# A change to a kernel

A Trainium2 kernel in raw Bass. Each change is traced through the code before it is run; then its result is given, and at the end why.

## The inputs

From the reference program:

~~~python
kernel_name = 'mk_prb_d1_jaxref_r8_d39e0a'
_drawn_inputs = setup_inputs
def setup_inputs(seed: int=0):
    np.random.seed(seed)
    _w = jnp.asarray
    def _L0_attn_setup():
        import jax, jax.numpy as jnp
        import numpy as np
        NUM_BUCKETS = 63
        def _rp_bucket(N):
            rel = jnp.arange(N)[None, :] - jnp.arange(N)[:, None]
            half = NUM_BUCKETS // 2
            return (jnp.clip(rel, -half, half) + half).astype(jnp.int32)
        key = jax.random.key(seed)
        ks = jax.random.split(key, 7)
        B, N, C, H = (4, 128, 128, 16)
        hd = C // H
        g = lambda k, shp, sc: jax.random.normal(k, shp, jnp.float32) * sc
        return {'x': g(ks[0], (B, N, C), 1.0), 'w_qkv': g(ks[1], (3 * C, C), C ** (-0.5)), 'w_proj': g(ks[2], (C, C), C ** (-0.5)), 'b_proj': jnp.zeros((C,), jnp.float32), 'rpe_q_table': g(ks[3], (H, hd, NUM_BUCKETS), 0.02), 'rpe_k_table': g(ks[4], (H, hd, NUM_BUCKETS), 0.02), 'rpe_v_table': g(ks[5], (H, NUM_BUCKETS, hd), 0.02)}
    _L0_attn_in = _L0_attn_setup()
    def _L0_ffn_setup():
        import jax, jax.numpy as jnp
        import numpy as np
        E = 64
        K = 6
        CAP = 64
        ROUTE_SCALE = 1.0
        key = jax.random.key(seed)
        ks = jax.random.split(key, 9)
        B, S, D, I = (2, 128, 128, 88)
        SI = 2 * I
        s = 0.02
        return {'x': jax.random.normal(ks[0], (B, S, D), jnp.float32), 'gate_w': jax.random.normal(ks[1], (E, D), jnp.float32) * s, 'gate_b': jnp.zeros((E,), jnp.float32), 'w1': jax.random.normal(ks[2], (E, I, D), jnp.float32) * s, 'w2': jax.random.normal(ks[3], (E, D, I), jnp.float32) * s, 'w3': jax.random.normal(ks[4], (E, I, D), jnp.float32) * s, 'ws1': jax.random.normal(ks[5], (SI, D), jnp.float32) * s, 'ws2': jax.random.normal(ks[6], (D, SI), jnp.float32) * s, 'ws3': jax.random.normal(ks[7], (SI, D), jnp.float32) * s}
    _L0_ffn_in = _L0_ffn_setup()
    _d = {'L0_attn_x': _L0_attn_in['x'], 'L0_attn_w_qkv': _L0_attn_in['w_qkv'], 'L0_attn_w_proj': _L0_attn_in['w_proj'], 'L0_attn_b_proj': _L0_attn_in['b_proj'], 'L0_attn_rpe_q_table': _L0_attn_in['rpe_q_table'], 'L0_attn_rpe_k_table': _L0_attn_in['rpe_k_table'], 'L0_attn_rpe_v_table': _L0_attn_in['rpe_v_table'], 'L0_ffn_gate_w': _L0_ffn_in['gate_w'], 'L0_ffn_gate_b': _L0_ffn_in['gate_b'], 'L0_ffn_w1': _L0_ffn_in['w1'], 'L0_ffn_w2': _L0_ffn_in['w2'], 'L0_ffn_w3': _L0_ffn_in['w3'], 'L0_ffn_ws1': _L0_ffn_in['ws1'], 'L0_ffn_ws2': _L0_ffn_in['ws2'], 'L0_ffn_ws3': _L0_ffn_in['ws3']}
    _x0 = _d['L0_attn_x']
    _d['L0_attn_x'] = jax.random.normal(jax.random.fold_in(jax.random.key(seed), 1), (4, 1024, 128), dtype=_x0.dtype)
    del _x0
    return _d
def setup_inputs(seed=0):
    import zlib
    import numpy as np
    out = dict(_drawn_inputs(seed))
    spreads = {'L0_attn_b_proj': (0.0, 0.367), 'L0_ffn_gate_b': (0.0, 0.8)}
    factors = {'L0_attn_rpe_q_table': 39.96,
     'L0_attn_rpe_k_table': 64.0,
     'L0_attn_rpe_v_table': 16.493,
     'L0_ffn_gate_w': 8.0,
     'L0_ffn_w1': 8.0,
     'L0_ffn_w2': 8.0,
     'L0_ffn_w3': 8.0,
     'L0_ffn_ws1': 8.0,
     'L0_ffn_ws2': 8.0,
     'L0_ffn_ws3': 8.0}
    for name, (base, spread) in spreads.items():
        noise = np.random.default_rng([zlib.crc32(name.encode()), seed]).standard_normal(out[name].shape)
        drawn = base * np.exp(spread * noise) if base else spread * noise
        out[name] = jnp.asarray(drawn.astype(out[name].dtype))
    for name, factor in factors.items():
        out[name] = (out[name] * factor).astype(out[name].dtype)
    return out
~~~

## The kernel

This version passes the check below. Parts that the changes do not touch are left out, as marked.

~~~python
from contextlib import ExitStack
import concourse.bass as bass
from concourse import mybir
F32 = mybir.dt.float32
BF16 = mybir.dt.bfloat16
I32 = mybir.dt.int32
ALU = mybir.AluOpType
ACT = mybir.ActivationFunctionType
AX = mybir.AxisListType
P = 128
COMBOS = 6
K_PART = [0, 0, 1, 1, 0, 2]
Q_PART = [0, 1, 0, 1, 2, 0]
TILE = 32
WIN = 3 * TILE
SPAN = 6 * TILE
# ... lines 17 to 27 stand in the diff
BLOCK = 1024
PER_HEAD = 1007
# ... lines 30 to 32 left out
LAG = 6
RING = 5
BIG = 1.0e30
def wait(eng, sem, value):
    if not isinstance(value, int) or value > 0:
        eng.wait_ge(sem, value)
def span(lo, hi, half):
    lo, hi = max(lo, 512 * half), min(hi, 512 * half + 512)
    return (lo, hi) if lo < hi else None
# ... lines 42 to 50 left out
def program(nc, x, wqkvg, w_proj, b_proj, rk_far, rq_far, rk_dist, rq_dist, rv_rows, rv_far,
            gate_b, w13, w2, ws1, ws3, ws2, ident_c, tri_c, kconst_c, vmask_c, slot_c, out):
    B, N, C = x.shape
    T = B * N
    NB = T // P
    G = T // 512
    H = 16
    HD = C // H
    HEADS = B * H
    NJ = N // P
    E = gate_b.shape[1]
    I = w13.shape[3]
# ... lines 63 to 65 left out
    CAP = 64
# ... lines 67 to 69 left out
    with ctx:
        def sb(name, shape, dt=F32):
            return ctx.enter_context(nc.sbuf_tensor(name, shape, dt))
        def sem(name):
            return ctx.enter_context(nc.semaphore(name))
        def dram(name, shape, dt=F32):
            return nc.dram_tensor(name, shape, dt, kind="Internal").ap()
        q_stack = dram("q_stack", [H * HD, COMBOS, T], BF16)
        k_stack = dram("k_stack", [H * HD, COMBOS, T], BF16)
        q_far = dram("q_far", [H, 6, T], BF16)
        k_far = dram("k_far", [H, 6, T], BF16)
        zero_d = dram("zero_d", [3, N], BF16)
        tab_stack = dram("tab_stack", [H * HD, COMBOS, 2, P], BF16)
        dq_d = dram("dq_d", [P, DROW])
        toe_d = dram("toe_d", [H, REACH, HD])
        aj_d = dram("aj_d", [2, 3, P, N], BF16)
# ... lines 86 to 88 left out
        X = sb("X", [P, NB, C])
        XNA = sb("XNA", [P, NB, C])
        VR = sb("VR", [P, B, NJ, H, HD])
        TV = sb("TV", [P, H, VARS, HD])
# ... lines 93 to 107 stand in the diff
        ysel = sb("ysel", [P, 4, HD])
        ymask = sb("ymask", [P, 4])
        Oev = sb("Oev", [P, 2, 256])
        mx = sb("mx", [TILE, 3, TILE])
        mparts = sb("mparts", [TILE, 3, TILE], BF16)
        rden = sb("rden", [P, 4, 2])
        ident = sb("ident", [P, P])
# ... lines 115 to 122 left out
        KT = sb("KT", [P, CAP + T // 8])
# ... lines 124 to 157 left out
        QP.append(QP1)
        KP.append(KP1)
        CP.append(CP1)
        KF, fz = cut(PT, fz, [P, 512])
        EX, fz = cut(PT, fz, [P, 2, 512])
        Z, fz = cut(PT, fz, [P, 1024])
# ... lines 164 to 172 stand in the diff
        ws1_s, at = cut(WTf, at, [P, 2 * I])
        ws3_s, at = cut(WTf, at, [P, 2 * I])
        ws2_s, at = cut(WTf, at, [P, 2, C])
        bp_s, at = cut(WTf, at, [P, C])
        cqk, at = cut(WTf, at, [P, 2, 2 * H])
        st6, at = cut(WTf, at, [P, NB, 6])
        mean, at = cut(WTf, at, [P, NB])
# ... lines 180 to 215 left out
        PS = ctx.enter_context(nc.psum_tensor("PS", [P, 8, 512], F32))
# ... lines 217 to 220 left out
        psum_zeroed, pads_set = sem("psum_zeroed"), sem("pads_set")
# ... lines 222 to 225 left out
        xt_psum, xt_ready, qk_psum, qf_ready, kf_ready = (
            sem("xt_psum"), sem("xt_ready"), sem("qk_psum"), sem("qf_ready"), sem("kf_ready"))
# ... lines 228 to 240 left out
        stack_in = [sem(f"stack_in{r}") for r in range(RING)]
        keys_in = [sem(f"keys_in{r}") for r in range(RING)]
        wt_in = [sem(f"wt_in{r}") for r in range(3)]
        s1_ready, s1_read, s2_ready, s2_read = (
            sem("s1_ready"), sem("s1_read"), sem("s2_ready"), sem("s2_read"))
        top_ready, top_psum, top_read, mparts_ready, mrow_in = (
            sem("top_ready"), sem("top_psum"), sem("top_read"), sem("mparts_ready"), sem("mrow_in"))
        dq_psum, dq_copied, dq_out, dq_in = sem("dq_psum"), sem("dq_copied"), sem("dq_out"), sem("dq_in")
        aj_psum, aj_high, aj_copied, aj_mid, aj_parts, aj_out = (
            sem("aj_psum"), sem("aj_high"), sem("aj_copied"), sem("aj_mid"), sem("aj_parts"), sem("aj_out"))
# ... lines 251 to 277 left out
        def after(g, count, n=1):
# ... lines 279 to 293 left out
        def place(h):
            pair, r = divmod(h, 2 * H)
# ... lines 296 to 303 stand in the diff
        ROWS_OUT = 16 * (G + 4)
        block = ctx.enter_context(nc.Block())
        @block.sync
        def _(sp):
            def parts_out(dst, src, part, sem_):
                for n in range(0, COMBOS, 2):
# ... lines 310 to 313 left out
                    sp.dma_start(dst[:, n:n + 2, :], view).then_inc(sem_, 16)
            xv = x.rearrange("b (j p) c -> p (b j) c", p=P)
            for g in range(4):
                n = NB // 4
                sp.dma_start(X[:, n * g:n * g + n, :], xv[:, n * g:n * g + n, :]).then_inc(x_in, 16)
            for dst, src in ((tres[:, 0, :], rk_dist), (tres[:, 1, :], rq_dist), (ident[:, :], ident_c)):
                sp.dma_start(dst, src).then_inc(tabs_in, 16)
            for dst, src in ((wq_s, wqkvg), (ws1_s, ws1), (ws3_s, ws3), (wp[:, :], w_proj),
                             (cqk[:, 0, :], rk_far), (cqk[:, 1, :], rq_far)):
                sp.dma_start(dst, src).then_inc(w_in, 16)
            sp.dma_start(ws2_s[0:I], ws2.rearrange("c i d -> i c d")).then_inc(w_in, 16)
            sp.dma_start(rvr_s, rv_rows.rearrange("m h d -> m (h d)")).then_inc(w_in, 16)
            sp.dma_start(rev_s, rows(ident_c, 3, [[1, P], [1, P]])).then_inc(w_in, 16)
# ... lines 327 to 336 left out
            sp.dma_start(toe_d[:, 0:edge, :].rearrange("h m d -> h (m d)"), Z[0:H, 0:edge * HD]).then_inc(toe_out, 16)
            sp.dma_start(rows(toe_d, (edge + DIST) * HD, [[8 * HD, edge // 8], [REACH * HD, H], [1, 8 * HD]]),
                         dq_e[0:edge // 8, :].rearrange("p (h x) -> p h x", h=H)).then_inc(toe_out, 16)
            sp.dma_start(toe_d[:, edge:edge + DIST, :].rearrange("h m d -> m h d"),
                         Ym[0:DIST, 0:C].rearrange("p (h d) -> p h d", h=H)).then_inc(toe_out, 16)
            sp.dma_start(dq_d[:, 0:64], Z[:, 0:64]).then_inc(zeros_out, 16)
            sp.dma_start(dq_d[:, 64 + N:DROW], Z[:, 0:DROW - 64 - N]).then_inc(zeros_out, 16)
            sp.dma_start(zero_d, Z[0:3, 0:N // 2].bitcast(BF16)).then_inc(zeros_out, 16)
            def stores(g, p, k2):
                tok = bass.ds(g * 512, 512)
# ... lines 347 to 351 left out
                for m in range(2):
                    sp.dma_start(q_far[:, 3 * m:3 * m + 3, tok], CP[p][16 * m:16 * m + 16, :, :]).then_inc(stacks_out[p], 16)
                    sp.dma_start(k_far[:, 3 * m:3 * m + 3, tok], CP[p][32 + 16 * m:48 + 16 * m, :, :]).then_inc(stacks_out[p], 16)
            for g in range(G):
                stores(g, g % 2, g // 2)
            sp.wait_ge(zeros_out, ZEROS)
            for p in range(2):
# ... lines 359 to 384 stand in the diff
                if on(-1) and fresh(h - 1):
                    wait(sp, y_psum, h - 1)
                    own = toe_d[bass.ds(place(h - 1)[1], 1), 0:SPAN, :].rearrange("a v d -> a (v d)")
                    sp.dma_start(TOE[:, :, :].rearrange("p a b -> p (a b)"),
                                 rows(own, own.offset, [[HD, P], [1, SPAN * HD]])).then_inc(toe_in, 16)
                if on(3):
                    sp.wait_ge(dq_out, 16 * (h + 4))
                    wait(sp, aj_parts, 2 * h + 6)
# ... lines 393 to 401 stand in the diff
                if on(2):
# ... lines 403 to 411 stand in the diff
                    load_results((h - hm + 3) // 6)
                if 0 <= h < (T + P) // (2 * (C + E)):
# ... lines 414 to 424 left out
                                 LG[:, QB * q:QB * q + QB, :]).then_inc(rows_out, 16)
                if on(3):
# ... lines 427 to 433 stand in the diff
                    load_w13(sp, {13: 1, 16: 2}[h])
                    load_w2(sp, {13: 1, 16: 2}[h])
# ... lines 436 to 444 left out
                if on(4):
                    sp.wait_ge(dq_copied, h + 5)
                    wait(sp, dq_in, 16 * (h + 4))
                    sp.dma_start(dq_d[:, 64:64 + N], dq_e[:, :]).then_inc(dq_out, 16)
# ... lines 449 to 467 left out
            for r in range(RING):
                sp.wait_ge(stack_in[r], QUERIES * len(range(r, HEADS, RING)))
                sp.wait_ge(keys_in[r], KEYS * len(range(r, HEADS, RING)))
            sp.wait_ge(dq_out, 16 * HEADS)
            ov = out.rearrange("b (j p) c -> p (b j) c", p=P)
            for g in range(G):
                sp.wait_ge(pj_add, g + 1)
                sp.dma_start(ov[:, g * 4:g * 4 + 4, :], X[:, g * 4:g * 4 + 4, :]).then_inc(stored, 16)
            sp.wait_ge(stored, 16 * G)
        @block.gpsimd
# ... lines 478 to 484 stand in the diff
                pool.memset(Vst[:, J, :, :, :], 1.0)
            pool.memset(zcol[:, :], 0.0).then_inc(zcol_set, 1)
            pool.sem_inc(pads_set, 1)
# ... lines 488 to 490 left out
            def group(g, p, k2):
# ... lines 492 to 498 left out
                pool.tensor_tensor(KP[p][:, 2, :], KR, zero_row, ALU.add).then_inc(k_cut, 1)
                pool.wait_ge(c_half, g + 1)
                gstep(pool.tensor_tensor(CR[0:64, :], CR[0:64, :], CP[p][0:64, 1, :], ALU.subtract), 4)
                pool.tensor_tensor(CP[p][0:64, 2, :], CR[0:64, :], zero_row[0:64, :], ALU.add).then_inc(c_cut, 1)
# ... lines 503 to 513 left out
            def combine(n, half):
                pool.wait_ge(y_in[n // 8], 16)
                wait(pool, acc_added, 16 * (2 * n + half))
# ... lines 517 to 520 left out
            def window(h, part):
                pool.wait_ge(s2_read, SLOTS * h + 8 * part + 8)
# ... lines 523 to 526 left out
                pool.tensor_copy(WP[:, 4 * part:4 * part + 4, :], src).then_inc(win_in[part], 1)
            def iteration(i, c, peeled):
# ... lines 529 to 533 left out
                if 0 <= h - 1 < HEADS:
                    window(h - 1, 1)
                if 0 <= h + 3 < HEADS:
                    wait(pool, aj_out, 16 * (h + 3))
                    for part in range(2):
                        low = ajp[:, 1:3, 4 * part:4 * part + 4, 0:DIST]
                        r1 = dq_s[:, 512 * part:512 * part + 512].rearrange("p (a n) -> p a n", n=P)[:, :, 0:DIST]
                        pool.wait_ge(aj_copied, 2 * h + 7 + part)
                        pool.tensor_copy(low[:, 0], r1).then_inc(aj_mid, 1)
                        pool.wait_ge(aj_mid, 2 * h + 7 + part)
                        pool.tensor_tensor(low[:, 1], r1, low[:, 0], ALU.subtract).then_inc(aj_parts, 1)
                if 0 <= h - (hm - SETS + 1) < SETS - 1:
# ... lines 546 to 557 left out
                if m == tiles + 1:
                    pool.wait_ge(acc_in, 64)
                    for g in range(G):
                        pool.tensor_tensor(X[:, 4 * g:4 * g + 4, :], X[:, 4 * g:4 * g + 4, :], Y[:, 4 * g:4 * g + 4, :],
                                           ALU.add).then_inc(y_added, 1)
# ... lines 563 to 573 left out
        def _(pe):
            def mm(o, l, r, start=True, stop=True):
                return pe.matmul(o, l, r, start=start, stop=stop, skip_group_check=True)
# ... lines 577 to 595 left out
            def group(g, p, k2):
                XTp = XT[:, p, :]
                pe.wait_ge(xt_ready, g + 1)
                wait(pe, cf_ready, g)
                mm(PS[:, 1, :], wq_s[:, 0:C], XTp).then_inc(qk_psum, 1)
                wait(pe, vg_copied, g)
                for q in range(4):
                    ins = mm(PS[:, 3 + q // 2, (q % 2) * 192:(q % 2) * 192 + 192], XT[:, p, q * P:(q + 1) * P],
                             wq_s[:, 2 * C:3 * C + E], start=q % 2 == 0)
# ... lines 605 to 611 stand in the diff
                pe.wait_ge(kf_ready, g + 1)
                mm(PS[0:I, 2, :], ws3_s[:, I:2 * I], XTp).then_inc(sh_psum, 1)
# ... lines 614 to 616 left out
                mm(PS[0:32, 1, :], cqk[:, 0, :], QF)
                mm(PS[32:64, 1, :], cqk[:, 1, :], KF).then_inc(c_psum, 1)
# ... lines 619 to 630 left out
            def keys_by_expert(q):
                pe.wait_ge(key_ready, q + 1)
                for a in range(4):
                    ins = pe.transpose(PS[:, 7, a * P:(a + 1) * P], RB[:, 2 * a:2 * a + 2, :].rearrange("p a e -> p (a e)"), ident[:, :])
                ins.then_inc(key_psum, 1)
            def lists_by_slot():
                pe.wait_ge(lists_ready, 1)
                for k in range(2):
# ... lines 639 to 688 stand in the diff
                if J == 0:
                    pe.wait_ge(v_ready, h + 1)
                    wait(pe, o_copied, h - 1)
                own = []
# ... lines 693 to 710 left out
            def near(h):
                own = [[(8 + 8 * q + a, 0) for a in range(8)] for q in range(4)]
# ... lines 713 to 726 left out
            def project(groups, heads):
# ... lines 728 to 733 left out
                pe.wait_ge(s2_read, SLOTS * HEADS)
# ... lines 735 to 743 left out
            def iteration(i, c, peeled):
                h = 4 * i + c
                on = lambda n: (not peeled) or 0 <= c + n < HEADS
                q_r, j_r = routing(h)
                for s in range(SLOTS):
# ... lines 749 to 752 left out
                        lists_by_slot()
                    if s == 4 and h == LISTS + 1:
# ... lines 755 to 762 stand in the diff
                        pe.transpose(PS[0:TILE, 6, 0:P], top[:, :], ident[:, :]).then_inc(top_psum, 1)
                    if s == 11 and on(4):
                        r = (h + 4) % RING
                        pe.wait_ge(stack_in[r], QUERIES * ((h + 4) // RING + 1))
                        misc_free(h, (top_read, h + 1), (on_ready, h - 1), (aj_copied, h + 4, 2))
# ... lines 768 to 777 stand in the diff
                        for a in range(2):
                            ins = pe.transpose(MISC[:, a * P:a * P + P], Oev[:, c % 2, a * P:a * P + P], ident[:, :])
                        ins.then_inc(fin_psum, 1)
                    if s == 5 and on(3):
                        r = (h + 3) % RING
                        misc_free(h, (top_read, h + 1), (dq_copied, h + 4))
                        pe.wait_ge(dq_in, 16 * (h + 4))
                        pe.wait_ge(keys_in[r], KEYS * ((h + 3) // RING + 1))
# ... lines 786 to 798 stand in the diff
                        misc_free(h, (top_read, h + 1), (on_ready, h - 1), (aj_copied, h + 4, 2), (dq_copied, h + 5))
                        pe.wait_ge(toe_in, 16 * sum(fresh(k) for k in range(h)))
                        for part in range(2):
                            pe.wait_ge(win_in[part], h)
# ... lines 803 to 823 left out
            pe.wait_ge(s1_read, SLOTS * (hm + 1))
            pe.wait_ge(s2_read, SLOTS * hm - LAG)
# ... lines 826 to 832 left out
            def hidden(e):
# ... lines 834 to 837 left out
                for m in range(4):
                    for w in range(2):
                        half, a = m // 2, m % 2
# ... lines 841 to 847 left out
            for e in range(QUADS):
# ... lines 849 to 857 left out
                for m in range(4):
                    half, a = m // 2, m % 2
# ... lines 860 to 867 left out
        def _(act):
# ... lines 869 to 874 left out
            def group(g, p, k2):
                act.wait_ge(qk_psum, 2 * g + 1)
# ... lines 877 to 910 left out
            def exps(i, c, u):
                h = 4 * i + c
                act.wait_ge(s2_ready, SLOTS * h + u + 1)
                J, half = u // 2, u % 2
                if isinstance(h, int) and h == 0 and u == 0:
                    act.wait_ge(pt_free, 1)
                if half == 0:
                    wait(act, pv_done, NJ * (h - 1) + J + 1)
                    wait(act, win_in[J // 4], h)
                act.activation(PT[:, TILE + N * J + 512 * half:TILE + N * J + 512 * half + 512],
                               PS[:, 2 + u % 2, :], ACT.Exp).then_inc(s2_read, 1)
            def project(groups):
                for g in groups:
                    act.wait_ge(pj_T, g + 1)
                    wait(act, pj_y, g - 1)
                    act.activation(CT[:, g % 2, :].rearrange("p (t q x) -> p q t x", q=4, x=TILE),
                                   PS[:, g % 2, :].rearrange("p (q t x) -> p q t x", q=4, x=TILE), ACT.Copy).then_inc(pj_Tc, 1)
            def iteration(i, c, peeled):
                h = 4 * i + c
                on = lambda n: (not peeled) or 0 <= c + n < HEADS
                for s in range(SLOTS):
# ... lines 932 to 937 left out
                    if s in (5, 6) and on(3):
                        part = s - 5
                        act.wait_ge(aj_psum, 2 * h + 7 + part)
# ... lines 941 to 985 left out
        def _(dve):
            n = [0]
            def step(ins):
# ... lines 989 to 995 stand in the diff
            ins.then_inc(bn_done, 1)
            dve.wait_ge(bn_done, 1)
            step(dve.tensor_copy(tmpn[:, 0, :], st6[:, :, 1]))
            step(dve.tensor_tensor(mean, tmpn[:, 0, :], st6[:, :, 4], ALU.add))
# ... lines 1000 to 1015 left out
            def shared_add(g):
                dve.wait_ge(z_psum, g + 1)
                dve.tensor_tensor(X[:, bass.ds(g * 4, 4), :], X[:, bass.ds(g * 4, 4), :],
                                  PS[:, 0, :].rearrange("p (q c) -> p q c", q=4), ALU.add).then_inc(z_added, 1)
# ... lines 1020 to 1064 left out
            dve.tensor_copy(identb[:, :], ident[:, :])
            step(dve.tensor_tensor(cqk[:, :, H:2 * H], cqk[:, :, H:2 * H], cqk[:, :, 0:H], ALU.subtract))
            dve.tensor_scalar(cqk[:, 1, :], cqk[:, 1, :], SC, None, ALU.mult).then_inc(cqk_scaled, 1)
            dve.wait_ge(tv_psum, 1)
            step(dve.tensor_copy(TV[:, :, :, :].rearrange("p h v d -> p v h d"),
# ... lines 1070 to 1075 stand in the diff
                ins = dve.tensor_scalar(tcol[:, blk:blk + 1], pcol, float(T - P * blk - P + 1), None, ALU.add)
            step(ins)
            step(dve.tensor_scalar(pcol, pcol, -1.0, float(P - 1), ALU.mult, ALU.add))
            dve.memset(KT[:, 0:CAP], 0.0)
            dve.memset(exb[:, :, :], 0.0).then_inc(exb_zeroed, 1)
            dve.tensor_reduce(ysel[:, :, :], ident[:, :].rearrange("p (q x d) -> p q d x", q=4, x=4), AX.X, ALU.add)
# ... lines 1082 to 1097 left out
            def route(q, j, s):
# ... lines 1099 to 1125 left out
                if s in (5, 10, 12, 15) and 3 <= j:
                    r, replace = divmod(4 * (j - 3) + (5, 10, 12, 15).index(s), 2)
                    first = lists[:, 8 * r:8 * r + 8]
# ... lines 1129 to 1138 left out
            def merge(r):
                if r == 0:
                    dve.wait_ge(halves_in, 2)
                both = KT[0:E, 0:2 * CAP]
                first = slots[:, 8 * r:8 * r + 8]
# ... lines 1144 to 1148 left out
            def tokens(part):
                key, tok, empty, dump = (tok_f[:, k, :] for k in range(4))
                if part == 0:
                    dve.wait_ge(lists_psum, 1)
                    dve.tensor_copy(key, PS[:, 7, 0:tiles]).then_inc(tok_read, 1)
# ... lines 1154 to 1171 left out
            def project(groups):
                dve.wait_ge(y_added, G)
                for g in groups:
                    dve.wait_ge(pj_y, g + 1)
                    dve.tensor_tensor(X[:, g * 4:g * 4 + 4, :], X[:, g * 4:g * 4 + 4, :],
                                      PS[:, 2 + g % 2, :].rearrange("p (a c) -> p a c", a=4), ALU.add).then_inc(pj_add, 1)
            dve.sem_inc(psum_zeroed, 1)
            def iteration(i, c, peeled):
                h = 4 * i + c
                on = lambda m: (not peeled) or 0 <= c + m < HEADS
                for s in range(SLOTS):
                    if projected(h if peeled else -1, s):
                        project(projected(h, s))
                    if s == 0 and on(0):
                        dve.wait_ge(s1_read, SLOTS * h + SLOTS)
                        wait(dve, top_psum, h)
                        dve.tensor_reduce(top[:, :], tops[:, h % 2, :, :].rearrange("p j c -> p c j"), AX.X, ALU.max).then_inc(top_ready, 1)
                    if on(1):
                        dve.wait_ge(s1_ready, SLOTS * (h + 1) + s + 1)
                        dve.tensor_reduce(tops[:, (h + 1) % 2, s // 2, 16 * (s % 2):16 * (s % 2) + 16],
                                          PS[:, s % 2, :].rearrange("p (c i) -> p c i", i=TILE), AX.X, ALU.max,
                                          apply_transpose=True).then_inc(s1_read, 1)
                    if s == 1 and on(0):
                        def hstep(ins, m):
# ... lines 1196 to 1202 stand in the diff
                        hstep(dve.tensor_copy(mparts[:, 0, :], mx[:, 0, :]), 1)
                        hstep(dve.tensor_tensor(mx[:, 1, :], mx[:, 0, :], mparts[:, 0, :], ALU.subtract), 2)
                        hstep(dve.tensor_copy(mparts[:, 1, :], mx[:, 1, :]), 3)
                        hstep(dve.tensor_tensor(mx[:, 2, :], mx[:, 1, :], mparts[:, 1, :], ALU.subtract), 4)
                        dve.tensor_copy(mparts[:, 2, :], mx[:, 2, :]).then_inc(mparts_ready, 1)
                    if s == 4 and on(0):
                        wait(dve, pv_done, NJ * (h - 1))
                        b, kind = place(h)
                        v = VR[:, b, :, kind, :]
                        t = TV[:, bass.ds(kind, 1), :, :].rearrange("p h v d -> p (h v) d")
                        dve.tensor_tensor(Vst[:, c % 2, :, :, 0:HD], v.unsqueeze(2).broadcast_to([P, NJ, VARS, HD]),
                                          t.unsqueeze(1).broadcast_to([P, NJ, VARS, HD]), ALU.add).then_inc(v_ready, 1)
                    if s == 9 and on(-2):
                        hh = h - 2
                        dve.wait_ge(fin_psum, h)
                        o = MISC[:, 0:256].rearrange("p (a q e) -> p q a e", a=2, q=4)
                        dve.reciprocal(rden[:, :, :], o[:, :, :, HD]).then_inc(rden_ready, 1)
                        dve.wait_ge(rden_ready, h - 1)
                        b, kind = place(hh)
                        dst = VR[:, b, :, kind, :].rearrange("p (q a) d -> p q a d", a=2)
                        dve.tensor_tensor(dst, o[:, :, :, 0:HD], rden[:, :, :].unsqueeze(3).broadcast_to([P, 4, 2, HD]),
                                          ALU.mult).then_inc(on_ready, 1)
                    if s in (6, 7) and on(3):
                        part = s - 6
                        dve.wait_ge(aj_high, 2 * h + 7 + part)
                        src = PS[:, 6 + part, :].rearrange("p (a n) -> p a n", n=P)[:, :, 0:DIST]
                        dst = dq_s[:, 512 * part:512 * part + 512].rearrange("p (a n) -> p a n", n=P)[:, :, 0:DIST]
                        dve.tensor_tensor(dst, src, ajp[:, 0, 4 * part:4 * part + 4, 0:DIST],
                                          ALU.subtract).then_inc(aj_copied, 1)
                    if s == 13 and on(-1):
                        dve.wait_ge(y_psum, h)
                        wait(dve, rel_done, h - 1)
                        dve.tensor_tensor(Ym[:, :].rearrange("p (t a x) -> p a t x", t=NJ, x=4),
                                          PS[:, 6, 0:256].rearrange("p (a t x) -> p a t x", t=NJ, x=4),
                                          ymask[:, :].unsqueeze(1).unsqueeze(1).broadcast_to([P, 8, NJ, 4]),
# ... lines 1238 to 1245 left out
                if c == -1:
# ... lines 1247 to 1251 left out
                    dve.memset(PT[:, TILE + NJ * N:], 0.0).then_inc(pt_free, 1)
# ... lines 1253 to 1280 left out
def kernel(**inputs):
# ... lines 1282 to 1285 left out
    H, HD, NBK = a["attn_rpe_q_table"].shape
    C = H * HD
    E, D = a["ffn_gate_w"].shape
    I = a["ffn_w1"].shape[1]
# ... lines 1290 to 1302 left out
    for v in range(8):
        for s in range(4):
            k = value_kind(v, s)
            if k is not None:
                vmask[k, v, TILE * s:TILE * s + TILE] = 1
    kc = np.zeros((9, 2, 1024), f32)
# ... lines 1309 to 1315 stand in the diff
        "w_proj": a["attn_w_proj"].T,
        "b_proj": a["attn_b_proj"].reshape(1, C),
# ... lines 1318 to 1337 left out
    for name, v in arrays.items():
        v = np.ascontiguousarray(v)
        feed[f"in_{name}"] = v
        args.append(nc.dram_tensor(f"in_{name}", v.shape, mybir.dt.from_np(v.dtype), kind="ExternalInput").ap())
# ... lines 1342 to 1345 left out
~~~

## The check

Each version is built for the chip and then run in the instruction-level simulator with its race detector on. The run must end, and the outputs must be finite and agree with the reference within bounds. A version can fail by a data race, a semaphore race, a deadlock, NaN or inf, wrong values, a read of memory that it has not written, or a refusal by the build. The simulator fills memory that was never written with NaN and refuses most reads of bytes that still belong to an earlier tile. The race detector takes semaphore waits and drains, with what follows from them, as order. Queue order serves between TensorE's matmuls and transposes, except in the row-tile case below; on another engine it does not order a compute instruction's write after an earlier compute instruction's read, whatever the distance. It also counts as data races, when nothing orders them, two engines on one PSUM bank and 32-partition quadrant, reads included; two matmuls from different row tiles of one tiling mode into one bank and quadrant; and two Pool instructions in which different Q7 cores both read or both write the same 16 partitions, the cores being counted from each operand's start partition. A wait on an engine's compute instruction covers its earlier compute instructions. Most reads of SBUF or PSUM bytes last written under another tensor's name are refused, padding included.

## Change 1, to the kernel above

~~~diff
--- before.py
+++ after.py
@@ -17,11 +17,10 @@
 REACH = SPAN + P - 1
 VARS = 2
 DIST = 4 * TILE - 1
-ROW_M = 64
-ROW_L = 73
-ROW_K = 73
-ROWS = 79
-FAR = ROWS - ROW_M
+ROW_M = 48
+ROW_L = 57
+ROWS = 63
+HALF = 64
 LOW = DIST - 1
 DROW = 1024 + 128
 SLOTS = 16
@@ -93,15 +92,16 @@
         PT = sb("PT", [P, TILE + NJ * N + TILE])
         tops = sb("tops", [P, 2, NJ, TILE])
         top = sb("top", [P, TILE])
-        Qs = sb("Qs", [ROWS, RING, N], BF16)
-        Ks = sb("Ks", [ROWS, RING, N], BF16)
-        tab = sb("tab", [ROWS, RING, 2, P], BF16)
-        WT = sb("WT", [P, 3, 2 * N])
+        Qs = sb("Qs", [P, RING, N], BF16)
+        Ks = sb("Ks", [P, RING, N // 2], BF16)
+        tab = sb("tab", [P, RING, 3, P], BF16)
+        WT = sb("WT", [P, 3 * 6 * N // 4])
         Vst = sb("Vst", [P, 2, NJ, VARS, 9])
         dq_e = sb("dq_e", [P, N])
         dq_s = sb("dq_s", [P, N])
         ajp = sb("ajp", [P, 3, NJ, P], BF16)
         eye3 = sb("eye3", [P, TILE], BF16)
+        eye64 = sb("eye64", [P, HALF], BF16)
         WP = sb("WP", [P, NJ, SPAN])
         TOE = sb("TOE", [P, SPAN, HD])
         Ym = sb("Ym", [P, 256])
@@ -164,9 +164,9 @@
         XT, fz = cut(PT, fz, [P, 2, 512])
         QF, fz = cut(PT, fz, [P, 512])
         assert fz <= TILE + NJ * N
-        WTf = WT[:, :, :].rearrange("p a b -> p (a b)")
+        WTf = WT[:, :]
         CT = WTf[:, 2 * N:3 * N].rearrange("p (a n) -> p a n", a=2)
-        WTb = WTf.bitcast(BF16).rearrange("p (r s j n) -> p r s j n", r=3, s=4, j=NJ)
+        WTb = WTf.bitcast(BF16).rearrange("p (r s j n) -> p r s j n", r=3, s=6, j=NJ // 2)
         at = 0
         HG, at = cut(WTf, at, [P, 2, 512])
         wq_s, at = cut(WTf, at, [P, 3 * C + E])
@@ -296,8 +296,10 @@
             return 2 * pair + r % 2, r // 2
         def rows(t, offset, pattern):
             return bass.AP(t.tensor, offset, pattern)
-        QUERIES = 16 * 4
-        KEYS = 16 * 3
+        QUERIES = 16 * 9
+        KEYS = 16 * 6
+        WINDOWS = 16 * 8
+        MAXIMA = 16 * 6
         STORES = 16 * (3 + 3 + 4)
         ZEROS = 16 * 3
         ACC_ZEROS = 16 * ((T + P) // (2 * (C + E)))
@@ -359,26 +361,41 @@
                 sp.wait_ge(stacks_out[p], STORES * (G // 2))
             sp.wait_ge(tabs_out, 96)
             sp.wait_ge(toe_out, 48)
-            sp.wait_ge(pads_set, 2)
+            sp.wait_ge(pads_set, 1)
             sp.wait_ge(psum_zeroed, 1)
             def load_queries(h):
                 (b, hh), r = place(h), h % RING
                 tok = slice(b * N, b * N + N)
-                sp.dma_start(Qs[0:48, r, :], q_stack[hh * HD:hh * HD + HD, :, tok].rearrange("d n t -> (d n) t")).then_inc(stack_in[r], 16)
-                sp.dma_start(tab[0:48, r, :, :],
-                             tab_stack[hh * HD:hh * HD + HD, :, :, :].rearrange("d n v p -> (d n) v p")).then_inc(stack_in[r], 16)
-                sp.dma_start(Qs[ROW_M:ROW_M + 3, r, :], zero_d).then_inc(stack_in[r], 16)
-                sp.dma_start(Qs[ROW_M + 6:ROW_M + 12, r, :], q_far[hh, :, tok]).then_inc(stack_in[r], 16)
+                for side in range(2):
+                    top_row = HALF * side
+                    sp.dma_start(Qs[top_row:top_row + 48, r, :],
+                                 q_stack[hh * HD:hh * HD + HD, :, tok].rearrange("d n t -> (d n) t")).then_inc(stack_in[r], 16)
+                    sp.dma_start(Qs[top_row + ROW_M:top_row + ROW_M + 3, r, :], zero_d).then_inc(stack_in[r], 16)
+                    sp.dma_start(Qs[top_row + ROW_M + 6:top_row + ROW_M + 12, r, :], q_far[hh, :, tok]).then_inc(stack_in[r], 16)
+                for v, row, m in ((0, 0, 0), (1, 0, 1), (1, HALF, 2)):
+                    sp.dma_start(tab[row:row + 48, r, m, :],
+                                 tab_stack[hh * HD:hh * HD + HD, :, v, :].rearrange("d n p -> (d n) p")).then_inc(stack_in[r], 16)
             def load_keys(h):
                 (b, hh), r = place(h), h % RING
                 tok = slice(b * N, b * N + N)
-                sp.dma_start(Ks[0:48, r, :], k_stack[hh * HD:hh * HD + HD, :, tok].rearrange("d n t -> (d n) t")).then_inc(keys_in[r], 16)
-                for m, row in ((0, ROW_M + 3), (1, ROW_M + 12)):
-                    sp.dma_start(Ks[row:row + 3, r, :], k_far[hh, 3 * m:3 * m + 3, tok]).then_inc(keys_in[r], 16)
+                by_side = lambda a: a.rearrange("n (g s y) -> s n g y", g=2, s=2)
+                for side in range(2):
+                    own = lambda row, n: Ks[HALF * side + row:HALF * side + row + n, r, :].rearrange("n (g y) -> n g y", g=2)
+                    sp.dma_start(own(0, 48), by_side(k_stack[hh * HD:hh * HD + HD, :, tok].rearrange("d n t -> (d n) t"))[side]
+                                 ).then_inc(keys_in[r], 16)
+                    for m, row in ((0, ROW_M + 3), (1, ROW_M + 12)):
+                        sp.dma_start(own(row, 3), by_side(k_far[hh, 3 * m:3 * m + 3, tok])[side]).then_inc(keys_in[r], 16)
             def load_results(n):
                 sp.dma_start(Y[:, 8 * n:8 * n + 8, :], yb_d[n * 1024:(n + 1) * 1024, :].rearrange("(a p) c -> p a c", p=P)).then_inc(y_in[n], 16)
-            def shear(p, part):
-                return rows(aj_d, (3 * p + part) * P * N + TILE - 1, [[N - 1, TILE], [TILE * N, 4], [1, N]])
+            def shear(p, part, side, s, count):
+                return rows(aj_d, (3 * p + part) * P * N + s * TILE * N + side * (N // 2) + TILE - 1,
+                            [[N - 1, TILE], [TILE * N, count], [1, N // 2]])
+            def load_windows(t):
+                for side in range(2):
+                    for row, planes, part, s in ((0, (0, 4), 0, 0), (TILE, (0, 4), 1, 0), (0, (4, 6), 2, 0), (TILE, (4, 6), 2, 2)):
+                        row += HALF * side
+                        sp.dma_start(WTb[row:row + TILE, t % 3, planes[0]:planes[1], :, :].rearrange("p s j n -> p s (j n)"),
+                                     shear(t % 2, part, side, s, planes[1] - planes[0])).then_inc(wt_in[t % 3], 16)
             def iteration(i, c, peeled):
                 h = 4 * i + c
                 on = lambda n: (not peeled) or 0 <= c + n < HEADS
@@ -393,9 +410,11 @@
                     sp.dma_start(dq_s[:, :], rows(dq_d, 1, [[DROW + 1, P], [1, N]])).then_inc(dq_in, 16)
                 if on(0):
                     sp.wait_ge(mparts_ready, h + 1)
-                    for n in range(3):
-                        sp.dma_start(Qs[ROW_M + n:ROW_M + n + 1, h % RING, :].rearrange("p (c j) -> p c j", j=TILE),
-                                     mparts[:, n, :]).then_inc(mrow_in, 16)
+                    for side in range(2):
+                        for n in range(3):
+                            row = HALF * side + ROW_M + n
+                            sp.dma_start(Qs[row:row + 1, h % RING, :].rearrange("p (c j) -> p c j", j=TILE),
+                                         mparts[:, n, :]).then_inc(mrow_in, 16)
                 if on(4):
                     wait(sp, s2_ready, SLOTS * h)
                     load_queries(h + 4)
@@ -403,9 +422,7 @@
                     t = h + 2
                     sp.wait_ge(aj_out, 16 * (t + 1))
                     wait(sp, s2_ready, SLOTS * h)
-                    for part in range(3):
-                        sp.dma_start(WTb[TILE * part:TILE * part + TILE, t % 3, :, :, :].rearrange("p s j n -> p s (j n)"),
-                                     shear(t % 2, part)).then_inc(wt_in[t % 3], 16)
+                    load_windows(t)
                 if on(4):
                     load_keys(h + 4)
                 if h - hm in (3, 9, 15):
@@ -427,7 +444,7 @@
                     t = h + 3
                     sp.wait_ge(aj_parts, 2 * t + 2)
                     if t > 1:
-                        sp.wait_ge(wt_in[(t - 2) % 3], 48 * ((t - 2) // 3 + 1))
+                        sp.wait_ge(wt_in[(t - 2) % 3], WINDOWS * ((t - 2) // 3 + 1))
                     sp.dma_start(aj_d[t % 2].rearrange("n p x -> p n x"), ajp[:, :, :, :].rearrange("p n j d -> p n (j d)")).then_inc(aj_out, 16)
                 if h in (13, 16):
                     sp.wait_ge(rows_out, 16 * (G + 3))
@@ -478,7 +495,7 @@
         def _(pool):
             pool.memset(Z, 0.0).then_inc(zero_set, 1)
             pool.dma_start(trib, tri_c).then_inc(c_in, 16)
-            pool.memset(Ks[0:ROW_M, :, :], 0.0)
+            pool.memset(Ks[:, :, :], 1.0)
             pool.memset(Qs[:, :, :], 1.0)
             pool.memset(tab[:, :, :, :], 0.0)
             for J in range(2):
@@ -605,7 +622,7 @@
                 ins.then_inc(vg_psum, 1)
                 if not isinstance(g, int) or g > 0:
                     shared_out(g - 1)
-                mm(PS[:, 2, :], wq_s[:, C:2 * C], XTp).then_inc(qk_psum, 1)
+                mm(PS[:, 2, :], wq_s[:, C:2 * C], XTp.rearrange("p (a b x) -> p b a x", a=2, b=2)).then_inc(qk_psum, 1)
                 mm(PS[0:I, 5, :], ws1_s[:, 0:I], XTp)
                 mm(PS[0:I, 6, :], ws3_s[:, 0:I], XTp).then_inc(sh_psum, 1)
                 mm(PS[0:I, 7, :], ws1_s[:, I:2 * I], XTp)
@@ -639,50 +656,63 @@
                     ins = mm(PS[CAP * k:CAP * k + CAP, 7, 0:tiles], slots[tiles * k:tiles * k + tiles, :],
                              ident[tiles * k:tiles * k + tiles, tiles * k:tiles * k + tiles])
                 ins.then_inc(lists_psum, 1)
-            def bias(bank, half, J, r):
-                ins = None
+            def pieces(J, half):
+                own = [[], []]
                 for s in range(4):
-                    t = 4 * J + s
-                    w = span(TILE * (t - 1), TILE * (t + 2), half)
-                    w = w and (max(w[0], 0), min(w[1], N))
-                    if w and w[0] < w[1]:
-                        a = w[0] - TILE * (t - 1)
-                        ins = mm(PS[TILE * s:TILE * s + TILE, bank, w[0] - 512 * half:w[1] - 512 * half],
-                                 eye3[0:WIN, :], WTb[0:WIN, r, s, J, a:a + w[1] - w[0]], start=False)
-                return ins
-            def scores(bank, half, J, r, r3):
-                pieces = []
-                for s in range(4):
-                    t = 4 * J + s
-                    own = []
+                    t, n = 4 * J + s, 0
                     for kind, a, b in (("U", 0, TILE * (t - 1)), ("L", max(0, TILE * (t - 1)), N)):
                         w = span(a, b, half)
                         if w:
-                            own.append((s, kind, w))
-                    pieces.append(own)
-                ins = None
+                            own[n].append((s, ROWS if kind == "U" else ROW_L, w))
+                            n += 1
+                return own
+            def near_columns(J, half):
+                own = []
+                for s in range(4):
+                    t = 4 * J + s
+                    w = span(max(TILE * (t - 1), 0), min(TILE * (t + 2), N), half)
+                    if w:
+                        own.append((s, w, w[0] - TILE * (t - 1)))
+                return own
+            def scores(h, bank, J, half, n):
+                ins, row, r = None, HALF * (J % 2), h % RING
+                for s, k, w in pieces(J, half)[n]:
+                    key = P * (J // 2) + TILE * s
+                    ins = mm(PS[TILE * s:TILE * s + TILE, bank, w[0] - 512 * half:w[1] - 512 * half],
+                             Ks[row:row + k, r, key:key + TILE], Qs[row:row + k, r, w[0]:w[1]], start=n == 0)
+                return ins
+            def bias(h, bank, J, half, low):
+                ins, row = None, HALF * (J % 2)
+                for s, w, a in near_columns(J, half):
+                    eye = eye64[row:row + HALF, TILE * (s // 2):TILE * (s // 2) + TILE] if low else eye3[row:row + HALF, :]
+                    ins = mm(PS[TILE * s:TILE * s + TILE, bank, w[0] - 512 * half:w[1] - 512 * half], eye,
+                             WTb[row:row + HALF, h % 3, 4 + s % 2 if low else s, J // 2, a:a + w[1] - w[0]], start=False)
+                return ins
+            def units(first, second):
+                last = {}
+                if first is not None:
+                    h, u = first
+                    if u == 0:
+                        pe.wait_ge(stack_in[h % RING], QUERIES * (h // RING + 1))
+                        pe.wait_ge(keys_in[h % RING], KEYS * (h // RING + 1))
+                        pe.wait_ge(wt_in[h % 3], WINDOWS * (h // 3 + 1))
+                    wait(pe, s1_read, SLOTS * h + u - 1)
+                if second is not None:
+                    h, u = second
+                    if u == 0:
+                        pe.wait_ge(mrow_in, MAXIMA * (h + 1))
+                    wait(pe, s2_read, SLOTS * h + u - 1)
+                both = [(k, h, 2 * k + u % 2, u // 2, u % 2) for k, (h, u) in enumerate((first or (0, -1), second or (0, -1))) if u >= 0]
                 for n in range(2):
-                    for own in pieces:
-                        if n < len(own):
-                            s, kind, w = own[n]
-                            k = ROWS if kind == "U" else ROW_L
-                            ins = mm(
-                               PS[TILE * s:TILE * s + TILE, bank, w[0] - 512 * half:w[1] - 512 * half],
-                               Ks[0:k, r, P * J + TILE * s:P * J + TILE * s + TILE],
-                               Qs[0:k, r, w[0]:w[1]], start=n == 0)
-                return bias(bank, half, J, r3) or ins
-            def unit(i, c, u, which):
-                h, r = c, c % RING
-                ready, read, bank = ((s1_ready, s1_read, 0), (s2_ready, s2_read, 2))[which]
-                if which == 0 and u == 0:
-                    pe.wait_ge(stack_in[r], QUERIES * (h // RING + 1))
-                    pe.wait_ge(keys_in[r], KEYS * (h // RING + 1))
-                    pe.wait_ge(wt_in[h % 3], 48 * (h // 3 + 1))
-                if which == 1 and u == 0:
-                    pe.wait_ge(mrow_in, 48 * (h + 1))
-                wait(pe, read, SLOTS * h + u - 1)
-                J, half = u // 2, u % 2
-                scores(bank + u % 2, half, J, r, h % 3).then_inc(ready, 1)
+                    for k, *unit in both:
+                        last[k] = scores(*unit, n) or last.get(k)
+                for low in range(2):
+                    for k, *unit in both:
+                        last[k] = bias(*unit, low) or last[k]
+                if first is not None:
+                    last[0].then_inc(s1_ready, 1)
+                if second is not None:
+                    last[1].then_inc(s2_ready, 1)
             def values(i, c, J):
                 h, p = 4 * i + c, c % 2
                 pe.wait_ge(s2_read, SLOTS * h + 2 * J + 2)
@@ -755,8 +785,8 @@
                         pe.wait_ge(tok_read, 1)
                     if projected(h if peeled else -1, s):
                         project(projected(h, s), HEADS // 2)
-                    if on(1):
-                        unit(i, c + 1, s, 0)
+                    behind = (h, s - LAG) if s >= LAG else (h - 1, s + SLOTS - LAG)
+                    units((h + 1, s) if on(1) else None, behind if 0 <= behind[0] < HEADS else None)
                     if s == 1 and on(0):
                         pe.wait_ge(top_ready, h + 1)
                         misc_free(h, (dq_copied, h + 4))
@@ -768,10 +798,6 @@
                         for a in range(2):
                             ins = mm(MISC[:, 512 * a:512 * a + 512], tab[:, r, 0, :], Qs[:, r, 512 * a:512 * a + 512])
                         ins.then_inc(dq_psum, 1)
-                    if s >= LAG and on(0):
-                        unit(i, c, s - LAG, 1)
-                    if s < LAG and on(-1):
-                        unit(i, c - 1, s + SLOTS - LAG, 1)
                     if s == 9 and on(-2):
                         misc_free(h, (aj_copied, h + 4, 2), (top_read, h + 1))
                         pe.wait_ge(o_copied, h - 1)
@@ -786,13 +812,12 @@
                         for part in range(2):
                             bank = 6 + part
                             for a in range(4):
-                                J = 4 * part + a
+                                J = 2 * a + part
                                 pe.matmul(PS[:, bank, a * P:a * P + DIST], dq_s[0:DIST, J * P:(J + 1) * P],
                                           ident[0:DIST, 0:DIST], start=a == 0, stop=False, is_transpose=True,
                                           skip_group_check=True)
                             for a in range(4):
-                                J = 4 * part + a
-                                ins = mm(PS[:, bank, a * P:a * P + DIST], Ks[:, r, J * P:(J + 1) * P], tab[:, r, 1, 0:DIST],
+                                ins = mm(PS[:, bank, a * P:a * P + DIST], Ks[:, r, a * P:(a + 1) * P], tab[:, r, 1 + part, 0:DIST],
                                          start=False)
                             ins.then_inc(aj_psum, 1)
                     if s == 13 and on(-1):
@@ -989,7 +1014,6 @@
                 n[0] += 1
                 ins.then_inc(dve_step, 1)
                 dve.wait_ge(dve_step, n[0])
-            dve.memset(Ks[ROW_M:ROWS, :, :], 1.0).then_inc(pads_set, 1)
             dve.wait_ge(x_in, 64)
             for k in range(NB):
                 ins = dve.bn_stats(st6[:, k, :], X[:, k, :])
@@ -1070,6 +1094,8 @@
                                  PS[:, 6, 0:2 * P].rearrange("p (v h d) -> p v h d", v=2, h=H)))
             step(dve.tensor_reduce(rmax, ident[:, :].rearrange("p (q m) -> p m q", m=TILE), AX.X, ALU.add))
             step(dve.tensor_copy(eye3[:, :], rmax))
+            step(dve.tensor_reduce(Ym[:, 0:HALF], ident[:, :].rearrange("p (q m) -> p m q", m=HALF), AX.X, ALU.add))
+            step(dve.tensor_copy(eye64[:, :], Ym[:, 0:HALF]))
             dve.wait_ge(c_in, 16)
             step(dve.tensor_reduce(pcol, trib, AX.X, ALU.add))
             for blk in range(NB):
@@ -1196,7 +1222,7 @@
                             ins.then_inc(max_step, 1)
                             dve.wait_ge(max_step, 4 * h + m)
                         dve.wait_ge(top_psum, h + 1)
-                        wait(dve, mrow_in, 48 * h)
+                        wait(dve, mrow_in, MAXIMA * h)
                         dve.tensor_reduce(mx[:, 0, :], PS[0:TILE, 6, 0:P].rearrange("p (g j) -> p j g", g=4), AX.X, ALU.max,
                                           negate=True).then_inc(top_read, 1)
                         dve.wait_ge(top_read, h + 1)
@@ -1309,7 +1335,6 @@
     kc[0:6, 0] = 1
     kc[0:3, 1] = 1
     kc[6:9, 1] = 1
-    kc = kc[:ROW_K - ROW_M]
     arrays = {
         "x": a["attn_x"],
         "wqkvg": np.concatenate([wqkv.T, a["ffn_gate_w"].T], axis=1),
~~~

### Trace

1. The diff, in order.
 - Constants: `ROW_M=48`, `ROW_L=57`, `ROWS=63`, `HALF=64`.
 - Buffers: `Qs`, `Ks` and `tab` get 128 partitions. `Ks` holds half the keys, `tab` has three planes, `WT` is flat, and `eye64` is new.
 - `WTb` becomes r=3, s=6, j=4.
 - Counts: `QUERIES` 144, `KEYS` 96, `WINDOWS` 128, `MAXIMA` 96, `pads_set` 1.
 - SP: queries load twice, keys load by side, `shear` gains a side, `load_windows` is new and loads by side, and the maxima go to the rows of both sides.
 - Pool: one memset of all of `Ks` to 1.0. The DVE memset is removed.
 - PE: K projection with permuted columns; `pieces`, `scores`, `bias`, `units` use row tiles 0 and 64; aj blocks are chosen by `J = 2 * a + part`.
 - DVE: `eye64` is built through `Ym`.
 - Host: `kc` keeps its whole length.

2. Space. `Ks` falls from 10240 to 5120 bytes and `WT` from 24576 to 18432. `tab` rises from 2560 to 3840 and `eye64` adds 128. The total falls. `WTb` needs 3·6·4·128·2 = 18432 bytes, exactly `WT`. The printed setup cuts through `mean` reach 2848 floats of 4608; the remaining cuts are left out.

3. Key order. The rearrange with a=2, b=2 stores a 512-token group as blocks 0, 2, 1, 3. `by_side` splits 1024 tokens as g=2, s=2, y=256, so side 0 takes blocks 0, 2, 4, 6 and side 1 takes 1, 3, 5, 7. `key = P * (J // 2) + TILE * s` with row `HALF * (J % 2)` matches: J=5 is column 256 on rows 64 and up. Closed.

4. Semaphore counts. Queries: two sides of three plus three tabs give 9·16 = 144. Keys: 2·3 = 6, so 96. Windows: 2·4 = 8, so 128. Maxima: 2·3 = 6, so 96. Each wait uses the matching constant, in the ring drain as well. `pads_set` loses one increment with the DVE memset, and its wait falls to 1.

5. Can one bank see two row tiles at once? At slot 8 the first unit is J=4 (row 0, bank 0) and the second is u=2, J=1 (row 64, bank 2). LAG is 6, so the parities of J always differ, and the banks differ through `2 * k + u % 2`. Bank 0 changes row tile between u=0 and u=2. For u=2, `wait(pe, s1_read, SLOTS * h + u - 1)` asks for 16h+1, so unit 0 was read, after its `s1_ready`. At the next head, u=0 asks for 16h-1, which covers unit 14. Bank pair 2/3 is guarded alike by `s2_read`. The row tiles never meet in a bank without order.

6. Low windows. Planes 4 and 5 on rows 0 to 31 hold s=0,1, and on rows 32 to 63 hold s=2,3. `eye64` columns `TILE * (s // 2)` pick the right 32 rows, and `4 + s % 2` the plane. High and middle parts sit on rows 0 to 31 and 32 to 63 and `eye3` adds them. The furthest shear element of a plane is 31·1023+31+512+511 past its strip base, inside its row. Closed.

7. Padding in the K=128 matmuls. `tab` is zeroed and only rows 0:48 of planes 0 and 1 and rows 64:112 of plane 2 are loaded. `Ks` and `Qs` are memset to 1.0 over all 128 partitions, so unused rows multiply a finite value by zero. The dq product is right, and aj part 1 takes side 1 with `tab` plane 2.

8. The aj storage order. Part 0 holds J=0,2,4,6 in `ajp` positions 0 to 3, part 1 holds the odd blocks in 4 to 7. `side * (N // 2)` in `shear` agrees, so the values land properly if the reads are good.

9. The aj reads of `dq_s`. Formerly part 0 transposed columns 0 to 511 and part 1 columns 512 to 1023. Now part 1 transposes `dq_s[0:DIST, J * P:(J + 1) * P]` for J=1,3,5,7, that is columns 128 to 255, 384 to 511, and two blocks above. DVE still writes `dq_s[:, 512 * part:512 * part + 512]`, so part 0 writes blocks 0 to 3, J=1 and J=3 among them. Does anything hold DVE part 0 until PE part 1 has read them?

10. A middle trip, h=10. PE issues both parts in slot 5. DVE part 0 runs at slot 6, after `dve.wait_ge(s1_ready, SLOTS * (h + 1) + s + 1)`, that is 183, met by the unit PE issues in slot 6, behind both aj parts. A wait covers earlier TensorE instructions, so this trip is ordered.

11. The first trip with `on(3)`, h=-3, peeled. `on(3)` is true as c+3=0, while `on(1)` is false as c+1=-2. `units` gets None for the first unit and the second head is negative, so no unit exists. DVE skips the `s1_ready` wait. It waits only on `aj_high >= 2·(-3)+7+0 = 1`. ACT's part 0 waits `aj_psum >= 1`, which is the increment on part 0's last matmul. PE then issues part 1's transposes with nothing between it and ACT or DVE. DVE's subtract, `dst` covering columns 128 to 254 and 384 to 510, writes the cells those transposes read. The other slot-5 waits on PE precede both parts.

12. Could a left-out line close it? ACT's wait is printed with `part = s - 5`, so its part 0 needs only the first increment, and DVE's wait of 1 is printed too. The trip h=-2 (`on(3)` true, `on(1)` false) repeats it with `aj_high >= 3`. The old column split kept each part's write over its own reads; that separation is gone.

13. `eye64` takes its source from `Ym[:, 0:HALF]`, produced and copied under `step`, each followed by a DVE wait. Whether another use of `Ym` borders it lies in lines left out.

14. Ranking. The counts, layouts, row tiles and padding close. The write-after-read on `dq_s` between PE part 1 and DVE part 0 is unordered in the prologue on every schedule, and the race detector should report it before output values matter. A data race is forecast.

Verdict before the run: it fails with a data race (chance of passing: 7 in 100).

### Result

The version failed with a data race.

~~~text
RaceCondition: Single-core race (core 0)
WRITE(dq_s) without proper synchronization with prior op READ(dq_s) which is PE instruction #206, but this WRITE is only synchronized with PE instructions through #205.
Prior Instruction I-4949 :  PE Matmult out=[dt.float32@PS_set+3584:[[4096, 128], [1, 127]]] in=[dt.float32@ident_set:[[128, 127], [1, 127]], dt.float32@dq_s_set+128:[[1024, 127], [1, 128]]] start_tensor_calc=True stop_tensor_calc=False is_transpose=True tile_size=(128, 128) tile_position=(0, 0) 
Current Instruction I-44595 : DVE TensorTensor wait:S[aj_high]>=1 out=[dt.float32@dq_s_set:[[1024, 128], [128, 4], [1, 127]]] in=[dt.float32@PS_set+3072:[[4096, 128], [128, 4], [1, 127]], dt.bfloat16@ajp_set:[[3072, 128], [128, 4], [1, 127]]] op=AluOpType.subtract  update:S[aj_copied]++1
~~~

## Trying a fix

Step 11 found it. PE #206 is part 1's first transpose: output `PS_set+3584` is bank 7, input `dq_s_set+128` is J=1. The DVE subtract's `aj_high>=1` reaches only #205. DVE part 0 must also wait for PE's part 1.

~~~diff
--- before.py
+++ after.py
@@ -1251,4 +1251,6 @@
                     if s in (6, 7) and on(3):
                         part = s - 6
+                        if part == 0:
+                            dve.wait_ge(aj_psum, 2 * h + 8)
                         dve.wait_ge(aj_high, 2 * h + 7 + part)
                         src = PS[:, 6 + part, :].rearrange("p (a n) -> p a n", n=P)[:, :, 0:DIST]
~~~

The count 2h+8 on `aj_psum` is part 1's increment, so every transpose has read `dq_s` before DVE part 0 writes, also at h=-3 and h=-2. Part 1 follows on the same engine. PE issues both parts without waiting for that DVE step, so no deadlock should arise, and space is unchanged. The remaining risk is a hidden fault in the row tiles, window loads or left-out lines; the printed counts and layouts look sound. Chance of passing: 80 in 100.

The patched version passed the check.

The run confirms that the added wait removes the race and that the rest passes in the simulator; the patched version was not run on a chip. It is a cure: both `on(1)`-false trips, h=-3 and h=-2, now order DVE part 0 after PE part 1. It gives up the overlap of those two there. In trips where `on(1)` holds, the `s1_ready` wait already gave that order. No part of the change is lost.

## Why change 1 failed

The rule is the check's: a write by one engine needs a wait that puts it after another engine's earlier read of the same cells. Before the change `J = 4 * part + a` kept part 1's reads in columns 512 and up, clear of DVE part 0's write, so no such wait was needed. The Trainium skill's architecture page calls unsynchronised access by two engines to one memory a real hazard, so on a chip part 1's transposes could read `dq_s` columns that DVE part 0 had already overwritten, depending on timing.

The trace in hindsight. Step 11 decided it, after step 9 raised the question. Step 10's middle trip holds: 16·11+7 = 183.

Step 2 is false in "reach 2848 floats of 4608". The cuts sum to 1024+448+176+176+256+128+64+192+32 = 2496; the fit is unaffected.

Step 12 took DVE's wait to cover part 0 only, though the lines that increment `aj_high` are left out; the message settles that. Step 13 left the neighbours of `Ym` open; the patched version keeps those lines, which settles it for the check. It also keeps the key layout and row tiling of steps 3 to 7.

To carry over. When a change permutes which blocks each half of a two-part pipeline reads, compare each part's in-place write range with the other part's reads, and test it in peeled trips where neighbouring waits are switched off.
